# A change to a kernel

A Trainium2 kernel in raw Bass. Each change is traced through the code before it is run; then its result is given, and at the end why.

## The inputs

From the reference program:

~~~python
kernel_name = 'mk_adj_resnorm_d4_adj_r2_0249e4'
~~~

The reference program's inputs, by name, type and shape:

~~~text
x: float32 [8, 1024, 128]
adj: float32 [1024, 1024]
L0_gnn_weight: float32 [128, 128]
L0_gnn_bias: float32 [128]
L1_gnn_q: float32 [128, 128]
L1_gnn_k: float32 [128, 128]
L1_gnn_v: float32 [128, 128]
L2_gnn_g_w: float32 [257]
L2_gnn_g_b: float32 []
L2_gnn_weight: float32 [128, 128]
L2_gnn_bias: float32 [128]
L3_gnn_weight: float32 [3, 1, 128, 128]
L3_gnn_bias: float32 [1, 1, 128]
~~~

## The kernel

This version passes the check below. Parts that the changes do not touch are left out, as marked.

~~~python
import concourse.bass as bass
from concourse import mybir
from contextlib import ExitStack
import numpy as np
F32 = mybir.dt.float32
F16 = mybir.dt.float16
U32 = mybir.dt.uint32
ALU = mybir.AluOpType
ACT = mybir.ActivationFunctionType
AX = mybir.AxisListType
B, N, D = 8, 1024, 128
P = 128
C = N // P
# ... lines 14 to 18 left out
X_UP = 16.0
SUM_UP = 4096.0
SJ_UP = 1024.0
W_DOWN = 1.0 / 32
# ... lines 23 to 25 left out
LO_UP = 2048.0
# ... lines 27 to 31 left out
LN_ARG = (4, 4, 5, 4)
LN_LINKS = (5, 5, 6, 5)
DVE_COPIES = 1
END_PARTS = ((0, 6), (6, 8))
END = 4
L2_LINKS = 4
# ... lines 38 to 43 stand in the diff
    def __init__(self, eng, sem, b, per):
        self.eng, self.sem, self.base, self.per, self.n = eng, sem, b * per, per, 0
    def mark(self, ins):
# ... lines 47 to 57 left out
        self.x3, self.xq, self.gr, self.pq, self.u, self.outb, self.acc = x3, xq, gr, pq, u, outb, acc
def adj_resnorm(nc, x, adj, adj_t, w_first, w2, w3, rows, out):
    ctx = ExitStack()
    with ctx:
# ... lines 62 to 68 left out
        a_hi = sb("a_hi", [P, C, N], F16)
        a_lo = sb("a_lo", [P, C, N], F16)
# ... lines 71 to 87 left out
        x0 = sb("x0", [P, C, D])
        xmax, xpow, xinv, c_y0 = (sb(n_, [P, 1]) for n_ in ("xmax", "xpow", "xinv", "c_y0"))
        x0s = sb("x0s", [P, 2, C, D], F16)
# ... lines 91 to 95 left out
        vhis = (sb("vhi", [P, C, AVW], F16), sb("vhib", [P, C, AVW], F16))
        vhss = (sb("vhs", [P, C, AVW], F16), sb("vhsb", [P, C, AVW], F16))
        vlos = (sb("vlo", [P, C, D], F16), sb("vlob", [P, C, D], F16))
        att = sb("att", [P, RING, N])
        p_hi, p_lo = sb("p_hi", [P, RING, N], F16), sb("p_lo", [P, RING, N], F16)
        xas = (sb("xa", [P, C, D]), sb("xb1", [P, C, D]))
        qT, kT, w0_sb, v_sb, m_sb = (xas[1][:, j] for j in range(5))
        x2s = sb("x2s", [P, 2, C, D], F16)
# ... lines 104 to 112 left out
        xq = sb("xq", [P, 2, N], F16)
# ... lines 114 to 116 left out
        stats = sb("stats", [P, 5, C, 2, 3])
        pair = sb("pair", [P, C, 2])
        minus_half = sb("minus_half", [P, C])
# ... lines 120 to 125 stand in the diff
        row_bufs.append(x2s[:].rearrange("p a c d -> p (a c d)").bitcast(F32))
        r0 = ps("r0", [P, N])
        r1 = ps("r1", [P, N])
# ... lines 129 to 134 stand in the diff
        z_end = Stage(cd(att[:, 0]), x1T, p_hi[:, 0:2], cd(att[:, 1]), cd(att[:, 2]), cd(att[:, 3]), r1)
        names = ("w_in bc_in wq_in iu_ok x_in x1_in ident_ok const_ok m_cp w3_c m_mm w_max w_sum w_red w_ok wj_c "
                 "dg_mm dg_hi dg_lo adj_hi adj_lo adj_up deg_ok sc_ok b3_ok "
                 "norm_sq norm_r dis_ok x_a x_b x_h x_max x_sum x_st x_hi x_lo "
                 "y0_mm y0_hi y0_lo p0_mm e0_c e0 x1t_mm x1t_hi x1t_lo g_mm g_hi g_lo v_mm v_hi v_s v_lo "
                 "s_mm th ex pm ph pl av_mm e1a e1a_c x2_hi sj_c e1b "
                 "sj_l xx_mm xb_c xb_ok y2_mm y2_hi y2_lo rr_mm p2_mm l2_c x3t_mm x3t_hi x3t_lo "
                 "r_mm r_hi r_lo p_mm p_cp u_mm u_ok t_mm q_ok q_hi q_lo o_mm fa f_c stored").split()
        names += [f"ln{k_}{end}" for k_ in range(4) for end in ("", "_r", "_v", "_a")]
        S = {n_: sem(n_) for n_ in names}
# ... lines 145 to 147 left out
        def half(h):
            return slice(h * HALF, (h + 1) * HALF)
        def chunk(c):
            return slice(c * P, (c + 1) * P)
        def half_chunks(h):
            return slice(h * C // 2, (h + 1) * C // 2)
        def is_first(i, n):
            return isinstance(i, int) and i == n
# ... lines 156 to 164 left out
        def _(sp):
            for h in range(2):
                sp.dma_start(x0[:, half_chunks(h)], x[0][:, half_chunks(h)]).then_inc(S[("x_a", "x_b")[h]], 16)
            for c in range(C):
                sp.dma_start(adjT[:, c, :], adj_t[chunk(c)]).then_inc(adj_in[c], 16)
# ... lines 170 to 173 left out
            for c in range(C):
# ... lines 175 to 179 left out
                sp.dma_start(row_bufs[c % len(row_bufs)], adj[chunk(c)]).then_inc(row_in[c], 16)
            out_v = out.rearrange("b (c p) d -> b p c d", p=P)
            sp.wait_ge(S["e0"], 1)
            sp.dma_start(x0[:], x[2]).then_inc(S["x_in"], 16)
            for i in range(2, B):
                if i < B - 1:
                    sp.wait_ge(S["e0"], i + 1)
                    sp.dma_start(x0[:], x[i + 1]).then_inc(S["x_in"], 16)
# ... lines 188 to 191 left out
            for h, (first, end) in enumerate(END_PARTS):
                sp.wait_ge(S["ln3_v"], h + 1)
                sp.wait_ge(S["ln3_a"], B + h)
                sp.dma_start(out_v[B - 1][:, first:end], z_end.outb[:, first:end]).then_inc(S["stored"], 16)
            sp.wait_ge(S["stored"], 16 * (B + 1))
        @block.gpsimd
        def _(pool):
# ... lines 199 to 206 left out
            def norm_root(k_, b):
                pool.wait_ge(S[f"ln{k_}"], LN_LINKS[k_] * b + LN_ARG[k_])
# ... lines 209 to 219 left out
            for i in range(1, B - 1):
                norm_root(2, i - 1)
                if i >= 2:
                    norm_root(3, i - 2)
                norm_root(1, i)
# ... lines 225 to 231 stand in the diff
            norm_root(3, B - 3)
            norm_root(3, B - 2)
            for h, part in enumerate(END_PARTS):
                hc = slice(*part)
                pool.wait_ge(S["ln3"], LN_LINKS[3] * (B - 1) + LN_ARG[3] * (h + 1))
                nc.gpsimd.tensor_tensor(small[:, END, ROOT, hc], small[:, END, ARG, hc], minus_half[:, hc],
                                        ALU.pow).then_inc(S["ln3_r"], 1)
        @block.scalar
        def _(act):
            def copy(dst, src, scale=1.0, **more):
                return nc.scalar.activation(dst, src, ACT.Copy, scale=scale, **more)
            def x0_hi(b):
                act.wait_ge(S["x_st"], 5 * (b + 1))
                copy(x0s[:, 0], x0_of(b)[:], xinv[:]).then_inc(S["x_hi"], 1)
            def first_x0_hi(h):
                act.wait_ge(S["x_st"], 5)
                copy(x0s[:, 0, half_chunks(h)], x0[:, half_chunks(h)], xinv[:]).then_inc(S["x_hi"], 1)
            for c in range(C):
                act.wait_ge(adj_in[c], 16)
                if c < C - 1:
                    copy(a_hi[:, c], adjT[:, c], ADJ_UP).then_inc(S["adj_hi"], 1)
                else:
                    for h in range(2):
                        copy(a_hi[:, c, half(h)], adjT[:, c, half(h)], ADJ_UP).then_inc(S["adj_hi"], 1)
# ... lines 256 to 258 left out
                if c == 1:
                    act.wait_ge(S["m_mm"], 1)
                    copy(m_sb, m7[:, 2 * P:3 * P]).then_inc(S["m_cp"], 1)
            def scale_adj(first, last_):
                for c in range(first, last_):
                    act.wait_ge(S["adj_lo"], c + 1 if c < C - 1 else C + 1)
                    copy(adjT[:, c], adjT[:, c], LO_UP * P_UP).then_inc(S["adj_up"], 1)
            def degrees(first, last_):
                for c in range(first, last_):
                    act.wait_ge(row_in[c], 16)
                    copy(junk[:, c * N:(c + 1) * N] if c < C - 1 else last_junk, row_bufs[c % len(row_bufs)], accum_out=deg[:, c:c + 1]).then_inc(S["deg_ok"], 1)
# ... lines 270 to 275 left out
            def norm(k_, b, t, first, end=C):
                act.wait_ge(S[f"ln{k_}"], LN_LINKS[k_] * (b + 1))
# ... lines 278 to 282 left out
            def copy_x2(b):
# ... lines 284 to 287 left out
                copy(x2s[:, 0], xas[b % 2][:], X_UP).then_inc(S["x2_hi"], 1)
            def y2_hi(b, h):
                act.wait_ge(S["y2_mm"], 2 * b + h + 1)
                copy(yT[:, 0, half(h)], y2_src(b, h), Y2_DOWN).then_inc(S["y2_hi"], 1)
            def x3t_hi(z, b, h):
                act.wait_ge(S["x3t_mm"], 2 * b + h + 1)
                copy(z.xq[:, 0, half(h)], z.acc[:, half(h)], X_UP).then_inc(S["x3t_hi"], 1)
# ... lines 295 to 299 left out
            def p_copy(z, b):
                act.wait_ge(S["p_mm"], b + 1)
                copy(z.pq[:], cd(z.acc[:]), R_DOWN * Q_DOWN).then_inc(S["p_cp"], 1)
# ... lines 303 to 309 left out
            def y0_hi(b, h, src):
                act.wait_ge(S["y0_mm"], 2 * b + h + 1)
                copy(yT[:, 0, half(h)], src, Y0_DOWN).then_inc(S["y0_hi"], 1)
            def x1t_hi(b, src):
                for h in range(2):
                    act.wait_ge(S["x1t_mm"], 2 * b + h + 1)
                    copy(xts[b % 2][:, 0, half(h)], src[:, half(h)], X_UP).then_inc(S["x1t_hi"], 1)
            def g_hi(b, src):
                for h in range(2):
                    act.wait_ge(S["g_mm"], 2 * b + h + 1)
                    copy(gs[b % 2][:, 0, half(h)], src[:, half(h)], W_DOWN).then_inc(S["g_hi"], 1)
            def v_hi(b, src):
                for h in range(2):
                    act.wait_ge(S["v_mm"], 2 * b + h + 1)
                    copy(vhis[b % 2][:, half_chunks(h), 0:D], cd(src[:])[:, half_chunks(h)], W_DOWN).then_inc(S["v_hi"], 1)
            def v_whole(b, src):
# ... lines 326 to 331 stand in the diff
            def exponent(i, t):
                t8, s = i * C, t % RING
                act.wait_ge(S["s_mm"], t8 + t + 1)
                if RING <= t8 + t < FULL * C + RING:
# ... lines 336 to 342 stand in the diff
            def p_hi_part(i, t):
                t8, s = i * C, t % RING
                act.wait_ge(S["pm"], t8 + t + 1)
                act.wait_ge(S["av_mm"], max(t8 + t - RING + 1, FULL * C))
                copy(p_hi[:, s], att[:, s], 1.0 / LO_UP).then_inc(S["ph"], 1)
# ... lines 348 to 352 left out
            def start():
                scale_adj(0, 3)
                y0_hi(0, 0, r1[:, half(0)])
                y0_hi(0, 1, r1[:, half(1)])
                degrees(0, 3)
                x0_hi(1)
                for h in range(2):
                    act.wait_ge(S["dg_mm"], h + 1)
                    copy(d_hi[:, half(h)], r0[:, half(h)], 1.0 / ADJ_UP).then_inc(S["dg_hi"], 1)
                scale_adj(3, C)
                degrees(3, 6)
                act.wait_ge(S["p0_mm"], 2)
                y0_hi(1, 0, m7[:])
                norm(0, 0, xas[0], V_CHUNKS)
                x1t_hi(0, r1)
                degrees(6, 7)
                g_hi(0, r2)
                y0_hi(1, 1, av[:, 2])
                v_whole(0, r1)
                for t in range(C):
                    exponent(0, t)
                    if t == 5:
                        degrees(7, 8)
                    if t == 6:
                        norm(0, 1, xas[1], V_CHUNKS)
                x1t_hi(1, r0)
                g_hi(1, r1)
                v_whole(1, r0)
                for t in range(C):
                    exponent(1, t)
                    if t == 3:
                        norm(1, 0, xas[0], V_CHUNKS)
                        copy_x2(0)
                act.wait_ge(S["p0_mm"], 4)
                y2_hi(0, 0)
                x0_hi(2)
# ... lines 389 to 400 stand in the diff
                    act.wait_ge(S["y0_mm"], 2 * (i + 1))
                    x0_hi(i + 1)
                y2_hi(i - 1, 1)
                if not last:
                    bias_rows()
                act.wait_ge(S["p2_mm"], i)
                y0_hi(i + 1, 0, r1[:, half(0)])
                norm(2, i - 1, x3, V_CHUNKS)
                if last:
                    norm(3, i - 2, outb, 0, C // 2)
                    act.wait_ge(S["o_mm"], 2 * (i - 1))
                for h in range(2):
                    x3t_hi(z_all, i - 1, h)
                y0_hi(i + 1, 1, r1[:, half(1)])
                r_hi(z_all, i - 1, 0)
                if last:
                    act.wait_ge(S["q_lo"], 2 * (i - 1))
                p_copy(z_all, i - 1)
                r_hi(z_all, i - 1, 1)
                for h in range(2):
                    row_squares(i + 1, h)
                norm(1, i, xas[i % 2], V_CHUNKS)
                q_hi(z_all, i - 1, 0)
                if last:
                    norm(3, i - 2, outb, C // 2)
                copy_x2(i)
                q_hi(z_all, i - 1, 1)
                norm(0, i + 1, xas[(i + 1) % 2], V_CHUNKS)
# ... lines 429 to 435 stand in the diff
                front(i)
                back(i)
# ... lines 438 to 444 stand in the diff
                l_.then_inc(S["ln1_a"], 1)
# ... lines 446 to 456 stand in the diff
            act.wait_ge(S["p2_mm"], B - 1)
            for h in range(2):
                y2_hi(B - 1, h)
            act.wait_ge(S["o_mm"], 2 * (B - 2))
# ... lines 461 to 478 left out
            for h, (first, end) in enumerate(END_PARTS):
                act.wait_ge(S["ln3"], LN_LINKS[3] * (B - 1) + 2 * LN_ARG[3] + 1 + h)
# ... lines 481 to 485 left out
        def _(dve):
            tt = nc.vector.tensor_tensor
            ts = nc.vector.tensor_scalar
            stt = nc.vector.scalar_tensor_tensor
# ... lines 490 to 497 left out
            def ln_arg(k_, b, cs=slice(0, C), at=None, before=0):
                ch = Count(dve, S[f"ln{k_}"], b, LN_ARG[k_])
                ch.base, ch.n = LN_LINKS[k_] * b + before, 1
                ch.wait()
                at = k_ if at is None else at
                st, sm = stats[:, at, cs], small[:, at, :, cs]
                me, mo = st[:, :, 0, 1], st[:, :, 1, 1]
                tt(sm[:, 0], me, mo, ALU.subtract)
                ch.mark(stt(sm[:, 2], st[:, :, 0, 2], 0.0 if k_ == 3 else D * EPS, st[:, :, 1, 2], ALU.add, ALU.add))
                stt(sm[:, 4], me, -1.0, mo, ALU.mult, ALU.subtract)
                ch.wait()
                if k_ == 3:
                    stt(sm[:, 1], sm[:, 0], 0.25, sm[:, 0], ALU.mult, ALU.mult)
                    ch.link(stt(sm[:, 3], sm[:, 2], 1.0 / D, eps_deg[:, cs], ALU.mult, ALU.add))
                    ch.mark(tt(sm[:, ARG], sm[:, 3], sm[:, 1], ALU.add))
                else:
                    ch.link(stt(sm[:, 1], sm[:, 0], 0.25, sm[:, 0], ALU.mult, ALU.mult))
                    if k_ == 2:
                        ch.link(stt(sm[:, 3], sm[:, 2], 1.0 / D, sm[:, 1], ALU.mult, ALU.add))
                        ch.mark(tt(sm[:, ARG], sm[:, 3], dis2[:, cs], ALU.mult))
                    else:
                        ch.mark(stt(sm[:, ARG], sm[:, 2], 1.0 / D, sm[:, 1], ALU.mult, ALU.add))
                ch.end()
# ... lines 521 to 567 left out
            def first_x0_lo(h):
                hc = half_chunks(h)
# ... lines 570 to 656 left out
            def split_lo(dst, src, scale, hi, name, count):
                dve.wait_ge(S[name + "_hi"], count)
                stt(dst, src, scale, hi, ALU.mult, ALU.subtract).then_inc(S[name + "_lo"], 1)
            def y2_lo(b, h):
                split_lo(yT[:, 1, half(h)], y2_src(b, h), Y2_DOWN, yT[:, 0, half(h)], "y2", 2 * b + h + 1)
            def sums_read(b, src):
                dve.wait_ge(S["xx_mm"], b + 1)
                nc.vector.tensor_copy(xs[:, 0:3], src[:, 0:3]).then_inc(S["xb_c"], 1)
# ... lines 665 to 672 left out
            def l2_read(ch, b, src):
                dve.wait_ge(S["rr_mm"], b + 1)
                nc.vector.tensor_copy(tmp[:, 0], src[:, 0:P])
                ch.mark(tt(r2b[:], src[:, P:2 * P], b2_bc[:], ALU.add))
# ... lines 677 to 696 left out
            def u_part(z, b):
# ... lines 698 to 700 left out
                stt(z.u[:], cd(r2), c_u, b3_rows[:], ALU.mult, ALU.add).then_inc(S["u_ok"], 1)
            def q_part(z, b, h):
                hc = half_chunks(h)
# ... lines 704 to 713 left out
            def end_sum(b, h):
                hc = half_chunks(h)
                dve.wait_ge(S["o_mm"], 2 * b + h + 1)
                stt(u[:, hc], cd(r0[:])[:, hc], c_o, u[:, hc], ALU.mult, ALU.add).then_inc(S["fa"], 1)
            def row_sums(b):
                ch = Count(dve, S["e1a_c"], b, 2)
                dve.wait_ge(S["av_mm"], C * (b + 1))
# ... lines 721 to 726 left out
            def attention_residual(b, j):
                o = (j % 3) * AVW
                xa = xas[b % 2]
                return stt(xa[:, j], av[:, j // 3, o:o + D], rinv[:, j:j + 1], xa[:, j], ALU.mult, ALU.add)
            def sj_low():
                return tt(one_sj[:, :, 2], sj[:], one_sj[:, :, 1], ALU.subtract)
            def sj_step(ch, b, step, low=True):
                if step == 0:
                    dve.wait_ge(S["ln1_a"], b + 1 + is_first(b, B - 1))
                    dve.wait_ge(S["ln1_v"], b + 1 + is_first(b, B - 1))
                    ch.link(tt(tmp[:], xas[b % 2][:], row(wj_bc[:]), ALU.mult))
                if step == 1:
                    ch.link(nc.vector.tensor_reduce(sj[:], tmp[:], AX.X, ALU.add))
                    nc.vector.tensor_copy(one_sj[:, :, 1], sj[:])
                if step == 2:
                    ch.link(tt(tmp[:], xas[b % 2][:], row(wi_bc[:]), ALU.mult))
                    if low:
                        sj_low()
                if step == 3:
                    ch.link(nc.vector.tensor_reduce(sig[:], tmp[:], AX.X, ALU.add))
                    ch.link(ts(sig[:], sig[:], wr_gb[:, 1:2], None, ALU.add))
                    ch.end()
            def x2_lo(b):
                dve.wait_ge(S["x2_hi"], b + 1)
                stt(x2s[:, 1], xas[b % 2][:], X_UP, x2s[:, 0], ALU.mult, ALU.subtract).then_inc(S["e1b"], 1)
            def mask(i, t):
                t8, s = i * C, t % RING
                dve.wait_ge(S["ex"], t8 + t + 1)
                tt(att[:, s], att[:, s], adjT[:, t, :], ALU.mult).then_inc(S["pm"], 1)
            def p_lo_part(i, t):
                t8, s = i * C, t % RING
                dve.wait_ge(S["ph"], t8 + t + 1 - FULL * C)
                stt(p_lo[:, s], p_hi[:, s], -LO_UP, att[:, s], ALU.mult, ALU.add).then_inc(S["pl"], 1)
            def y0_lo(b, h, src):
                split_lo(yT[:, 1, half(h)], src, Y0_DOWN, yT[:, 0, half(h)], "y0", 2 * b + h + 1)
            def x1t_lo(b, src):
                for h in range(2):
                    split_lo(xts[b % 2][:, 1, half(h)], src[:, half(h)], X_UP, xts[b % 2][:, 0, half(h)], "x1t", 2 * b + h + 1)
            def g_lo(b, src):
                for h in range(2):
                    split_lo(gs[b % 2][:, 1, half(h)], src[:, half(h)], W_DOWN, gs[b % 2][:, 0, half(h)], "g", 2 * b + h + 1)
            def v_lo(b, src):
                for h in range(2):
                    hc = half_chunks(h)
                    split_lo(vlos[b % 2][:, hc], cd(src[:])[:, hc], W_DOWN, vhis[b % 2][:, hc, 0:D], "v", 2 * b + h + 1)
            class Rows:
                def __init__(self, b):
                    self.b, self.xa = b, xas[b % 2]
                    self.ch = Count(dve, S["e0_c"], 0, row_links(b + 1) - row_links(b))
                    self.ch.base = row_links(b)
                    self.scale = small[:, 4, 2, 0:1]
                def begin(self):
                    self.ch.link(ts(self.scale, c_y0[:], c_w0, None, ALU.mult))
                def y_half(self, h, src):
                    hc = half_chunks(h)
# ... lines 782 to 809 left out
            def start():
# ... lines 811 to 872 left out
                l_.then_inc(S["e1a"], 1)
                mask(1, 1)
                dve.wait_ge(S["e1a"], 1)
# ... lines 876 to 884 left out
                sj_ch = Count(dve, S["sj_c"], 0, 5)
# ... lines 886 to 891 left out
                sj_low().then_inc(S["sj_l"], 1)
                mask(1, 7)
                l2_ch = Count(dve, S["l2_c"], 0, L2_LINKS)
# ... lines 895 to 900 left out
                l2_read(l2_ch, 0, r0)
                l2_rank_one(l2_ch, z_all, 0)
                y2_lo(0, 1)
                return l2_ch
            def relu_residual(i):
                dve.wait_ge(S["fa"], 2 * (i - 1))
# ... lines 907 to 926 stand in the diff
                    if t == 3:
# ... lines 928 to 934 stand in the diff
            def back(i, l2_ch):
                last = i >= 2
                xa, xn = xas[i % 2], xas[(i + 1) % 2]
                sj_ch = Count(dve, S["sj_c"], i, 5)
                if last:
                    y2_lo(i - 1, 1)
# ... lines 941 to 957 left out
                l_.then_inc(S["e1a"], 1)
# ... lines 959 to 963 left out
                dve.wait_ge(S["e1a"], i + 1)
# ... lines 965 to 982 left out
                q_lo(z_all, i - 1, 1)
                for k_ in range(2):
# ... lines 985 to 1042 stand in the diff
            sums(B - 1)
            for h in range(2):
                x3t_lo(z_all, B - 2, h)
            sj_step(sj_ch, B - 1, 2, False)
            sj_step(sj_ch, B - 1, 3)
            for h in range(2):
# ... lines 1049 to 1055 stand in the diff
            ln_begin(2, B - 1, z_end.x3)
            u_part(z_all, B - 2)
            q_part(z_all, B - 2, 0)
# ... lines 1059 to 1076 left out
            dve.wait_ge(S["fa"], 2 * (B - 1))
            dve.wait_ge(S["stored"], 16 * (B - 2))
            stt(outb[:], u[:], 0.0, x3[:], ALU.max, ALU.add).then_inc(S["f_c"], 1)
# ... lines 1080 to 1083 left out
            def end_part(h, first, end):
                hc = slice(first, end)
                dve.wait_ge(S["o_mm"], 2 * B - 1 + h)
                stt(z.u[:, hc], cd((r1[:], r2)[h])[:, hc], c_o, z.u[:, hc], ALU.mult, ALU.add).then_inc(S["fa"], 1)
                dve.wait_ge(S["fa"], 2 * B - 1 + h)
                stt(z.outb[:, hc], z.u[:, hc], 0.0, z.x3[:, hc], ALU.max, ALU.add).then_inc(S["f_c"], 1)
                dve.wait_ge(S["f_c"], B + h)
                chunk_stats(END, z.outb, range(first, end)).then_inc(S["ln3"], 1)
# ... lines 1092 to 1107 left out
        def _(pe):
            mm = nc.tensor.matmul
# ... lines 1110 to 1116 left out
            mm(m7[:, 4:5], ones[:], xmax[:], start=True, stop=True).then_inc(S["x_sum"], 1)
            keep_busy(2)
            pe.wait_ge(S["wq_in"], 16)
            pe.wait_ge(S["x_st"], 1)
            mm(m7[:, 2 * P:3 * P], qT, kT, start=True, stop=True).then_inc(S["m_mm"], 1)
            pe.wait_ge(S["ident_ok"], 3)
            keep_busy(11)
            def split_product(dst, s_hi, s_lo, m_hi, m_lo, start, stop):
                mm(dst, s_hi, m_hi, start=start, stop=False, skip_group_check=True)
                mm(dst, s_hi, m_lo, start=False, stop=False, skip_group_check=True)
                return mm(dst, s_lo, m_hi, start=False, stop=stop, skip_group_check=True)
# ... lines 1128 to 1144 left out
            def laplacian_part(dst, src, h, first, end):
                for j in range(h * C // 2, (h + 1) * C // 2):
                    for m in range(first, end):
                        l_ = split_product(dst[:, chunk(j)], a_hi[:, m, chunk(j)], a_lo[:, m, chunk(j)],
                                           src[:, 0, chunk(m)], src[:, 1, chunk(m)], m == 0 and j == h * C // 2, m == C - 1)
                return l_
# ... lines 1151 to 1173 left out
            def loop_blocks():
                for h in range(2):
                    for m in range(h * C // 2, (h + 1) * C // 2):
                        dst = r0[:, chunk(m)]
                        mm(dst, ident_up[:], a_hi[:, m, chunk(m)], start=True, stop=False, skip_group_check=True)
                        mm(dst, ident_up[:], a_lo[:, m, chunk(m)], start=False, stop=False, skip_group_check=True)
# ... lines 1180 to 1195 stand in the diff
                            skip_group_check=True)
                l_.then_inc(S["xx_mm"], 1)
            def sums_w2(dst, b):
                pe.wait_ge(S["xb_ok"], b + 1)
                mm(dst[:, 0:P], xb[:, 0], w2_sb[:], start=True, stop=True)
                mm(dst[:, P:2 * P], xb[:, 1], w2_sb[:], start=True, stop=True).then_inc(S["rr_mm"], 1)
            def weights_sum(part, first, end):
                pe.wait_ge(S["w_max"], end)
                mm(m7[:, 3 * P:3 * P + end - first], ones[:], wmax[:, first:end], start=True, stop=True).then_inc(S["w_sum"], 1)
            for c in range(C):
                if c == 3:
                    weights_sum(0, 0, 3)
                if c in (0, C // 2):
                    pe.wait_ge(S["x_lo"], 1 + 2 * c // C)
# ... lines 1210 to 1222 left out
            def row_max_sum(b):
                pe.wait_ge(S["x_max"], b + 1)
                mm(m7[:, 4:5], ones[:], xmax[:], start=True, stop=True).then_inc(S["x_sum"], 1)
# ... lines 1226 to 1230 left out
            def g_product(b, dst):
                xt = xts[b % 2]
                for h in range(2):
                    pe.wait_ge(S["x1t_lo"], 2 * b + h + 1)
                    split_product(dst[:, half(h)], ms[:, 0], ms[:, 1], xt[:, 0, half(h)], xt[:, 1, half(h)],
                                  True, True).then_inc(S["g_mm"], 1)
            def v_product(b, dst):
                for h in range(2):
# ... lines 1239 to 1245 stand in the diff
                l_.then_inc(S["s_mm"], 1)
            def next_scores(i, t):
                pe.wait_ge(S["th"], i * C + t - 1)
# ... lines 1249 to 1260 stand in the diff
                vhi, vlo, vhs = vhis[i % 2], vlos[i % 2], vhss[i % 2]
                pe.wait_ge(S["pl"], (i - FULL) * C + t + 1)
                for j in range(C):
                    o = (j % 3) * AVW
                    acc = av[:, j // 3, o:o + D + 1]
                    mm(acc, p_hi[:, s, chunk(j)], vhi[:, t, 0:D + 1], start=(t == 0 and j % 3 == 0), stop=False,
                       skip_group_check=True)
                    mm(acc[:, 0:D], p_hi[:, s, chunk(j)], vlo[:, t, :], start=False, stop=False, skip_group_check=True)
                    l_ = mm(acc, p_lo[:, s, chunk(j)], vhs[:, t, 0:D + 1], start=False, stop=(t == C - 1),
                            skip_group_check=True)
                l_.then_inc(S["av_mm"], 1)
            def start():
# ... lines 1273 to 1278 left out
                pe.wait_ge(S["x_lo"], 3)
# ... lines 1280 to 1287 left out
                pe.wait_ge(S["g_lo"], 2)
# ... lines 1289 to 1293 left out
                pe.wait_ge(S["v_hi"], 2)
# ... lines 1295 to 1302 left out
                pe.wait_ge(S["th"], C - 1)
                x1_t(1, r0)
                attend(0, 5)
                pe.wait_ge(S["th"], C)
                g_product(1, r1)
                v_product(1, r0)
                pe.wait_ge(S["g_lo"], 4)
# ... lines 1310 to 1312 left out
                pe.wait_ge(S["v_hi"], 4)
# ... lines 1314 to 1317 left out
                pe.wait_ge(S["e1a"], 1)
# ... lines 1319 to 1324 left out
                pe.wait_ge(S["x_st"], 11)
                pe.wait_ge(S["e1b"], 1)
# ... lines 1327 to 1334 left out
                pe.wait_ge(S["th"], 2 * C)
                pe.wait_ge(S["sj_l"], 1)
                sum_x2(r0)
                adj_x2_part(0, 4, r0)
                adj_x2_part(0, 5, r0)
                attend(1, 6)
                sums_w2(r0, 0)
# ... lines 1342 to 1366 stand in the diff
                adj_x2(1)
                pe.wait_ge(S["e1a"], i)
                attend(i, 0)
                next_scores(i, 4)
                attend(i, 1)
# ... lines 1372 to 1398 stand in the diff
                    pe.wait_ge(S["x_lo"], i + 3)
                    adj_x0(0, 0, ahead)
                pe.wait_ge(S["y2_lo"], 2 * i)
                pe.wait_ge(S["th"], (i + 1) * C)
                project(r0, yT, w2s[:, 0], w2s[:, 1]).then_inc(S["p2_mm"], 1)
                pe.wait_ge(S["x_lo"], i + 3)
# ... lines 1405 to 1408 left out
                transpose_half(r0, x3, 0).then_inc(S["x3t_mm"], 1)
                pe.wait_ge(S["ln2_a"], i)
                transpose_half(r0, x3, 1).then_inc(S["x3t_mm"], 1)
                adj_x0(1, C - 3)
                pe.wait_ge(S["e1a"], i + 1)
                for h in range(2):
                    pe.wait_ge(S["x3t_lo"], 2 * (i - 1) + h + 1)
                    project_half(r2, xq, w3s[:, 0, 0], w3s[:, 0, 1], h).then_inc(S["r_mm"], 1)
                project(r0, xq, w3s[:, 1, 0], w3s[:, 1, 1]).then_inc(S["p_mm"], 1)
# ... lines 1418 to 1423 left out
                project_half(r2, xq, w3s[:, 2, 0], w3s[:, 2, 1], 1).then_inc(S["u_mm"], 1)
                laplacian_part(r0, rs, 0, C // 2, C).then_inc(S["t_mm"], 1)
                apply_laplacian(r0, rs, C // 2, C).then_inc(S["t_mm"], 1)
                pe.wait_ge(S["q_lo"], 2 * i - 1)
                laplacian_part(r0, xq, 0, 0, C // 2)
                pe.wait_ge(S["q_ok"], 2 * i)
                laplacian_part(r0, xq, 1, 0, C // 2)
                x1_t(i + 1, r1)
                pe.wait_ge(S["q_lo"], 2 * i)
                laplacian_part(r0, xq, 0, C // 2, C).then_inc(S["o_mm"], 1)
# ... lines 1434 to 1440 stand in the diff
                                       src[:, 0, chunk(m)], src[:, 1, chunk(m)], m == 0, m == C - 1)
                return l_
            def x3_t(z, b):
# ... lines 1444 to 1447 left out
            def r_product(z, b):
                for h in range(2):
                    pe.wait_ge(S["x3t_lo"], 2 * b + h + 1)
                    project_half(r2, z.xq, w3s[:, 0, 0], w3s[:, 0, 1], h).then_inc(S["r_mm"], 1)
            def p_product(z):
                project(z.acc, z.xq, w3s[:, 1, 0], w3s[:, 1, 1]).then_inc(S["p_mm"], 1)
            def u_product(z, b):
                pe.wait_ge(S["r_lo"], 2 * b + 1)
                project_half(r2, z.xq, w3s[:, 2, 0], w3s[:, 2, 1], 0)
                pe.wait_ge(S["r_lo"], 2 * b + 2)
                project_half(r2, z.xq, w3s[:, 2, 0], w3s[:, 2, 1], 1).then_inc(S["u_mm"], 1)
            start()
            back(1)
# ... lines 1461 to 1476 stand in the diff
            sums_w2(av[:, 2], B - 1)
            pe.wait_ge(S["e1a"], B + 1)
            r_product(z_all, B - 2)
# ... lines 1480 to 1482 left out
            apply_laplacian(r0, rs, 0, C // 2).then_inc(S["t_mm"], 1)
# ... lines 1484 to 1489 left out
            last_chunk(r0, rs, C // 2, C).then_inc(S["t_mm"], 1)
# ... lines 1491 to 1495 left out
            for h in range(2):
                apply_laplacian(r0, xq, h * C // 2, (h + 1) * C // 2).then_inc(S["o_mm"], 1)
            pe.wait_ge(S["q_lo"], 2 * B)
            for h, (first, end) in enumerate(END_PARTS):
                if h == 1:
                    pe.wait_ge(S["u_ok"], B)
                apply_laplacian((r1, r2)[h], z_end.xq, first, end).then_inc(S["o_mm"], 1)
# ... lines 1503 to 1529 left out
~~~

## The check

Each version is built for the chip and then run in the instruction-level simulator with its race detector on. The run must end, and the outputs must be finite and agree with the reference within bounds. A version can fail by a data race, a semaphore race, a deadlock, NaN or inf, wrong values, a read of memory that it has not written, or a refusal by the build. The simulator fills memory that was never written with NaN and refuses most reads of bytes that still belong to an earlier tile. The race detector takes semaphore waits and drains, with what follows from them, as order. Queue order serves between TensorE's matmuls and transposes, except in the row-tile case below; on another engine it does not order a compute instruction's write after an earlier compute instruction's read, whatever the distance. It also counts as data races, when nothing orders them, two engines on one PSUM bank and 32-partition quadrant, reads included; two matmuls from different row tiles of one tiling mode into one bank and quadrant; and two Pool instructions in which different Q7 cores both read or both write the same 16 partitions, the cores being counted from each operand's start partition. A wait on an engine's compute instruction covers its earlier compute instructions. Most reads of SBUF or PSUM bytes last written under another tensor's name are refused, padding included.

## Change 1, to the kernel above

~~~diff
--- before.py
+++ after.py
@@ -38,6 +38,7 @@
 V_CHUNKS = 5
 AVW = 130
 FULL = 2
+END_FULL = C - 3
 RING = 4
 AHEAD = 3
 class Count:
@@ -120,6 +121,7 @@
         small = sb("small", [P, 5, 8, C])
         rsum, rinv = sb("rsum", [P, 9]), sb("rinv", [P, C])
         v_full = [t[:].rearrange("p r n -> p (r n)").bitcast(F32)[:, 0:C * AVW].rearrange("p (c d) -> p c d", c=C) for t in (p_hi, p_lo)]
+        v_end = x0[:].rearrange("p c d -> p (c d)")[:, 0:(C - END_FULL) * AVW].rearrange("p (c d) -> p c d", d=AVW)
         junk = att[:].rearrange("p r n -> p (r n)").bitcast(F16)
         last_junk = u[:].rearrange("p c d -> p (c d)").bitcast(F16)[:, 0:N]
         row_bufs = [t[:].rearrange("p c d -> p (c d)") for t in (pq, u, tmp)]
@@ -129,6 +131,12 @@
         av = ps("av", [P, 3, HALF])
         m7 = ps("m7", [P, HALF])
         r2 = av[:].rearrange("p a n -> p (a n)")[:, 0:N]
+        def is_full(i, t):
+            return isinstance(i, int) and (i < FULL or (i == B - 1 and t >= END_FULL))
+        def scores_at(i, t):
+            if i >= 2 and t == 0:
+                return r2
+            return (r1, r0)[(t + (i != 1)) % 2]
         def cd(ap):
             return ap.rearrange("p (c d) -> p c d", c=C)
         z_all = Stage(x3, xq, rs, pq, u, outb, r0)
@@ -225,7 +233,7 @@
                 row_root(i + 1)
                 norm_root(0, i + 1)
             for h in range(2):
-                pool.wait_ge(S["ln1"], LN_LINKS[1] * (B - 1) + LN_ARG[1] * (h + 1))
+                pool.wait_ge(S["ln1"], LN_LINKS[1] * (B - 1 + h) + LN_ARG[1])
                 inverse_root(small[:, 1, ROOT, half_chunks(h)], small[:, 1, ARG, half_chunks(h)]).then_inc(S["ln1_r"], 1)
             norm_root(2, B - 2)
             norm_root(2, B - 1)
@@ -326,6 +334,9 @@
                 for h in range(2):
                     act.wait_ge(S["v_mm"], 2 * b + h + 1)
                     copy(v_full[b][:, half_chunks(h), 0:D], cd(src[:])[:, half_chunks(h)], W_DOWN / LO_UP).then_inc(S["v_hi"], 1)
+            def v_whole_end(src):
+                act.wait_ge(S["v_mm"], 2 * B)
+                copy(v_end[:, :, 0:D], cd(src[:])[:, END_FULL:], W_DOWN / LO_UP).then_inc(S["v_hi"], 1)
             def v_scaled(b):
                 act.wait_ge(S["v_hi"], 2 * (b + 1))
                 copy(vhss[b % 2][:, :, 0:D], vhis[b % 2][:, :, 0:D], 1.0 / LO_UP).then_inc(S["v_s"], 1)
@@ -336,7 +347,7 @@
                     act.wait_ge(S["av_mm"], t8 + t - RING + 1)
                 elif t8 + t >= RING:
                     act.wait_ge(S["pl"], t8 + t - RING + 1 - FULL * C)
-                dst = (r1, r0)[(t + (i == 0)) % 2]
+                dst = scores_at(i, t)
                 nc.scalar.activation(att[:, s], dst[:], ACT.Tanh, scale=c_tanh).then_inc(S["th"], 1)
                 act.wait_ge(S["th"], t8 + t + 1)
                 nc.scalar.activation(att[:, s], att[:, s], ACT.Exp, scale=TANH_CAP).then_inc(S["ex"], 1)
@@ -389,12 +400,15 @@
             def front(i):
                 for t in range(C):
                     exponent(i, t)
-                    if t >= 1:
+                    if t == 0 and i == B - 1:
+                        v_scaled(i)
+                    if t >= 1 and not is_full(i, t - 1):
                         p_hi_part(i, t - 1)
                     if t == 5 and i < B - 1:
                         act.wait_ge(S["p0_mm"], 2 * (i + 1))
                         y2_hi(i - 1, 0)
-                p_hi_part(i, C - 1)
+                if not is_full(i, C - 1):
+                    p_hi_part(i, C - 1)
             def back(i):
                 last = i >= 2
                 if last:
@@ -429,7 +443,10 @@
                 x1t_hi(i + 1, r1)
                 g_hi(i + 1, r2)
                 v_hi(i + 1, r1)
-                v_scaled(i + 1)
+                if i == B - 2:
+                    v_whole_end(r1)
+                else:
+                    v_scaled(i + 1)
             start()
             back(1)
             for i in range(2, B - 1):
@@ -438,7 +455,7 @@
             front(B - 1)
             xa = xas[(B - 1) % 2]
             def last_norm(h):
-                act.wait_ge(S["ln1"], LN_LINKS[1] * (B - 1) + 2 * LN_ARG[1] + 1 + h)
+                act.wait_ge(S["ln1"], LN_LINKS[1] * (B + h))
                 for j in range(h * C // 2 + C // 4, (h + 1) * C // 2):
                     l_ = nc.scalar.activation(xa[:, j], xa[:, j], ACT.Identity, scale=small[:, 1, ROOT, j:j + 1],
                                               bias=small[:, 1, SHIFT, j:j + 1])
@@ -446,11 +463,11 @@
             def last_x2(h):
                 act.wait_ge(S["ln1_v"], B + h)
                 act.wait_ge(S["ln1_a"], B + h)
-                copy(x2s[:, 0, half_chunks(h)], xa[:, half_chunks(h)], X_UP).then_inc(S["x2_hi"], 1)
+                copy(x0s[:, 0, half_chunks(h)], xa[:, half_chunks(h)], X_UP).then_inc(S["x2_hi"], 1)
             y2_hi(B - 2, 0)
-            y2_hi(B - 2, 1)
             last_norm(0)
             last_x2(0)
+            y2_hi(B - 2, 1)
             last_norm(1)
             last_x2(1)
             norm(2, B - 2, x3, V_CHUNKS)
@@ -907,20 +924,23 @@
                 if i > 2:
                     dve.wait_ge(S["stored"], 16 * (i - 2))
                 stt(outb[:], u[:], 0.0, x3[:], ALU.max, ALU.add).then_inc(S["f_c"], 1)
-            def front(i):
+            def front(i, sj_ch):
                 nxt = i < B - 1
                 l2_ch = Count(dve, S["l2_c"], i - 1, L2_LINKS)
-                sums_read(i - 1, m7)
+                mask(i, 0)
+                sums_read(i - 1, m7 if nxt else av[:, 2])
                 if nxt:
                     x0_scale_read(i + 1)
                 sums(i - 1)
-                mask(i, 0)
-                l2_read(l2_ch, i - 1, m7)
+                if nxt:
+                    sj_step(sj_ch, i - 1, 3)
+                l2_read(l2_ch, i - 1, m7 if nxt else av[:, 2])
                 if nxt:
                     x0_scales(i + 1)
                 for t in range(1, C):
                     mask(i, t)
-                    p_lo_part(i, t - 1)
+                    if not is_full(i, t - 1):
+                        p_lo_part(i, t - 1)
                     if t == 4:
                         dve.wait_ge(S["f_c"], i - 1)
                         l2_rank_one(l2_ch, z_all, i - 1)
@@ -928,7 +948,8 @@
                         relu_residual(i)
                     if t == 5 and nxt:
                         y2_lo(i - 1, 0)
-                p_lo_part(i, C - 1)
+                if not is_full(i, C - 1):
+                    p_lo_part(i, C - 1)
                 if nxt:
                     x0_lo(i + 1)
                 return l2_ch
@@ -985,58 +1006,67 @@
                     sj_step(sj_ch, i, k_)
                 x1t_lo(i + 1, r1)
                 sj_step(sj_ch, i, 2)
+                g_lo(i + 1, r2)
                 end_sum(i - 1, 0)
-                g_lo(i + 1, r2)
                 v_lo(i + 1, r1)
                 if i + 2 < B:
                     x0_max(i + 2)
+                else:
+                    sj_step(sj_ch, i, 3)
+                    dve.wait_ge(S["x_lo"], B + 1)
+                    nc.vector.memset(v_end[:, :, D:D + 1], 1.0 / LO_UP)
                 end_sum(i - 1, 1)
-                sj_step(sj_ch, i, 3)
-            back(1, start())
+                return sj_ch
+            sj_ch = back(1, start())
             for i in range(2, B - 1):
-                back(i, front(i))
-            front(B - 1)
+                sj_ch = back(i, front(i, sj_ch))
+            front(B - 1, None)
             xa = xas[(B - 1) % 2]
             dve.wait_ge(S["f_c"], B - 2)
             ln_stats(3, B - 3, outb)
             row_sums(B - 1)
-            def last_arg(h):
+            def last_residual(h):
                 for j in range(h * C // 2, (h + 1) * C // 2):
                     l_ = attention_residual(B - 1, j)
                 l_.then_inc(S["e1a"], 1)
+            def last_stats(h):
                 dve.wait_ge(S["e1a"], B + h)
                 chunk_stats(1, xa, range(h * C // 2, (h + 1) * C // 2)).then_inc(S["ln1"], 1)
-                ln_arg(1, B - 1, half_chunks(h), None, LN_ARG[1] * h)
             def last_norm(h):
                 dve.wait_ge(S["ln1_r"], B + h)
                 shift(small[:, 1, :, half_chunks(h)]).then_inc(S["ln1"], 1)
-                dve.wait_ge(S["ln1"], LN_LINKS[1] * (B - 1) + 2 * LN_ARG[1] + 1 + h)
+                dve.wait_ge(S["ln1"], LN_LINKS[1] * (B + h))
                 for j in range(h * C // 2, h * C // 2 + C // 4):
                     l_ = ts(xa[:, j], xa[:, j], small[:, 1, ROOT, j:j + 1], small[:, 1, SHIFT, j:j + 1], ALU.mult, ALU.add)
                 l_.then_inc(S["ln1_v"], 1)
             def last_x2_lo(h):
                 hc = half_chunks(h)
                 dve.wait_ge(S["x2_hi"], B + h)
-                stt(x2s[:, 1, hc], xa[:, hc], X_UP, x2s[:, 0, hc], ALU.mult, ALU.subtract).then_inc(S["e1b"], 1)
-            last_arg(0)
-            last_arg(1)
+                stt(x0s[:, 1, hc], xa[:, hc], X_UP, x0s[:, 0, hc], ALU.mult, ALU.subtract).then_inc(S["e1b"], 1)
+            last_residual(0)
+            last_stats(0)
+            ln_arg(1, B - 1, half_chunks(0))
+            last_residual(1)
+            last_norm(0)
+            last_stats(1)
+            last_x2_lo(0)
+            ln_arg(1, B - 1, half_chunks(1), None, LN_LINKS[1])
             y2_lo(B - 2, 0)
-            last_norm(0)
             y2_lo(B - 2, 1)
             last_norm(1)
-            last_x2_lo(0)
-            last_x2_lo(1)
             l2_ch = Count(dve, S["l2_c"], B - 2, L2_LINKS)
             l2_ch.n = 2
             l2_row(l2_ch, z_all)
+            last_x2_lo(1)
             l2_end(l2_ch, z_all, B - 2)
             ln_begin(2, B - 2, x3)
             sj_ch = Count(dve, S["sj_c"], B - 1, 5)
             for k_ in range(2):
                 sj_step(sj_ch, B - 1, k_)
             ln_shift(2, B - 2)
+            dve.wait_ge(S["ln2"], LN_LINKS[2] * (B - 1))
+            sj_low().then_inc(S["sj_l"], 1)
             ln_norm(2, B - 2, x3)
-            sj_low().then_inc(S["sj_l"], 1)
             y2_lo(B - 1, 0)
             y2_lo(B - 1, 1)
             sums_read(B - 1, av[:, 2])
@@ -1049,7 +1079,7 @@
                 r_lo(z_all, B - 2, h)
             l2_ch = Count(dve, S["l2_c"], B - 1, L2_LINKS)
             l2_read(l2_ch, B - 1, av[:, 2])
-            dve.wait_ge(S["pl"], C * (B - FULL))
+            dve.wait_ge(S["av_mm"], C * B)
             l2_rank_one(l2_ch, z_end, B - 1)
             l2_row(l2_ch, z_end)
             l2_end(l2_ch, z_end, B - 1)
@@ -1180,16 +1210,17 @@
                         l_ = mm(dst, ident_up[:], ident_up[:], start=False, stop=True, skip_group_check=True)
                     l_.then_inc(S["dg_mm"], 1)
             def adj_x2_part(b, part, dst=None):
+                xs2 = x0s if is_first(b, B - 1) else x2s
                 h, m0 = part // 4, 2 * (part % 4)
                 if part == 4 and dst is None:
                     pe.wait_ge(S["y2_lo"], 2 * b + 1)
                 dst = m7[:] if dst is None else dst[:, half(h)]
                 for m in range(m0, m0 + 2):
-                    l_ = split_product(dst, x2s[:, 0, m], x2s[:, 1, m], a_hi[:, m, half(h)], a_lo[:, m, half(h)],
+                    l_ = split_product(dst, xs2[:, 0, m], xs2[:, 1, m], a_hi[:, m, half(h)], a_lo[:, m, half(h)],
                                        m == 0, m == C - 1)
                 if part % 4 == 3:
                     l_.then_inc(S["y2_mm"], 1)
-            def sum_x2(dst):
+            def sum_x2(dst, x2s=x2s):
                 for j in range(C):
                     mm(dst[:, 0:3], x2s[:, 0, j], one_sj[:, j], start=(j == 0), stop=False, skip_group_check=True)
                     l_ = mm(dst[:, 0:2], x2s[:, 1, j], one_sj[:, j, 0:2], start=False, stop=(j == C - 1),
@@ -1239,7 +1270,7 @@
                     project_half(dst, xts[b % 2], vs[:, 0], vs[:, 1], h).then_inc(S["v_mm"], 1)
             def scores(i, t):
                 xt, g = xts[i % 2], gs[i % 2]
-                dst = (r1, r0)[(t + (i == 0)) % 2]
+                dst = scores_at(i, t)
                 for h in range(2):
                     l_ = split_product(dst[:, half(h)], xt[:, 0, chunk(t)], xt[:, 1, chunk(t)],
                                        g[:, 0, half(h)], g[:, 1, half(h)], True, True)
@@ -1249,12 +1280,13 @@
                 scores(i, t)
             def attend(i, t):
                 s = t % RING
-                if i < FULL:
-                    pe.wait_ge(S["v_hi"], 2 * (i + 1))
+                if is_full(i, t):
+                    vf = v_full[i][:, t] if i < FULL else v_end[:, t - END_FULL]
+                    pe.wait_ge(S["v_hi"], 2 * (i + 1) + (i == B - 1))
                     pe.wait_ge(S["pm"], i * C + t + 1)
                     for j in range(C):
                         o = (j % 3) * AVW
-                        l_ = mm(av[:, j // 3, o:o + D + 1], att[:, s, chunk(j)], v_full[i][:, t, 0:D + 1],
+                        l_ = mm(av[:, j // 3, o:o + D + 1], att[:, s, chunk(j)], vf[:, 0:D + 1],
                                 start=(t == 0 and j % 3 == 0), stop=(t == C - 1), skip_group_check=True)
                     l_.then_inc(S["av_mm"], 1)
                     return
@@ -1342,25 +1374,49 @@
                 adj_x2_part(0, 6, r0)
                 attend(1, 7)
                 adj_x2_part(0, 7, r0)
+            def last_front():
+                i = B - 1
+                pe.wait_ge(S["e1b"], i)
+                pe.wait_ge(S["y2_lo"], 2 * (i - 1))
+                adj_x2_part(i - 1, 0)
+                pe.wait_ge(S["th"], i * C + 1)
+                sum_x2(av[:, 2])
+                pe.wait_ge(S["fa"], 2 * (i - 1))
+                next_scores(i, 2)
+                sums_w2(av[:, 2], i - 1)
+                next_scores(i, 3)
+                adj_x2_part(i - 1, 1)
+                next_scores(i, 4)
+                pe.wait_ge(S["l2_c"], L2_LINKS * (i - 1) + 1)
+                pe.wait_ge(S["e1a"], i)
+                attend(i, 0)
+                next_scores(i, 5)
+                attend(i, 1)
+                next_scores(i, 6)
+                attend(i, 2)
+                adj_x2_part(i - 1, 2)
+                next_scores(i, 7)
+                for t in range(3, C):
+                    attend(i, t)
+                adj_x2_part(i - 1, 3)
+                pe.wait_ge(S["th"], (i + 1) * C)
+                for part in range(4, 8):
+                    adj_x2_part(i - 1, part, r0)
             def front(i):
-                nxt = i < B - 1
                 def adj_x2(part):
                     if part == 0:
                         pe.wait_ge(S["l2_c"], L2_LINKS * (i - 1) + 1)
                     adj_x2_part(i - 1, part)
                 pe.wait_ge(S["v_lo"], 2 * (i + 1 - FULL))
-                scores(i, 0)
-                pe.wait_ge(S["fa"], 2 * (i - 1))
                 scores(i, 1)
-                if nxt:
-                    pe.wait_ge(S["y2_lo"], 2 * (i - 1))
-                    row_max_sum(i + 1)
+                pe.wait_ge(S["y2_lo"], 2 * (i - 1))
+                row_max_sum(i + 1)
                 pe.wait_ge(S["e1b"], i)
                 pe.wait_ge(S["y2_lo"], 2 * (i - 1))
                 sum_x2(m7)
+                pe.wait_ge(S["fa"], 2 * (i - 1))
                 next_scores(i, 2)
-                if nxt:
-                    pe.wait_ge(S["x_st"], 5 * (i + 1) + 1)
+                pe.wait_ge(S["x_st"], 5 * (i + 1) + 1)
                 sums_w2(m7, i - 1)
                 next_scores(i, 3)
                 adj_x2(0)
@@ -1372,27 +1428,17 @@
                 adj_x2(2)
                 next_scores(i, 5)
                 attend(i, 2)
-                if nxt:
-                    adj_x2(3)
+                adj_x2(3)
                 next_scores(i, 6)
                 attend(i, 3)
                 next_scores(i, 7)
                 attend(i, 4)
-                if nxt:
-                    adj_x2(4)
-                    attend(i, 5)
-                    for part in range(5, 8):
-                        adj_x2(part)
-                    attend(i, 6)
-                    attend(i, 7)
-                else:
-                    attend(i, 5)
-                    attend(i, 6)
-                    attend(i, 7)
-                    adj_x2(3)
-                    pe.wait_ge(S["th"], (i + 1) * C)
-                    for part in range(4, 8):
-                        adj_x2_part(i - 1, part, r0)
+                adj_x2(4)
+                attend(i, 5)
+                for part in range(5, 8):
+                    adj_x2(part)
+                attend(i, 6)
+                attend(i, 7)
             def back(i):
                 ahead = 2 * is_first(i, 1)
                 if ahead:
@@ -1434,7 +1480,17 @@
                 pe.wait_ge(S["u_ok"], i)
                 g_product(i + 1, r2)
                 v_product(i + 1, r1)
-                laplacian_part(r0, xq, 1, C // 2, C).then_inc(S["o_mm"], 1)
+                laplacian_part(r0, xq, 1, C // 2, 5)
+                pe.wait_ge(S["g_lo"], 2 * (i + 2))
+                scores(i + 1, 0)
+                if i == B - 2:
+                    laplacian_part(r0, xq, 1, 5, 6)
+                    pe.wait_ge(S["v_lo"], 2 * (B - FULL))
+                    pe.wait_ge(S["v_hi"], 2 * B + 1)
+                    scores(B - 1, 1)
+                    laplacian_part(r0, xq, 1, 6, C).then_inc(S["o_mm"], 1)
+                else:
+                    laplacian_part(r0, xq, 1, 5, C).then_inc(S["o_mm"], 1)
             def last_chunk(dst, src, first, end):
                 for m in range(first, end):
                     l_ = split_product(dst[:, chunk(C - 1)], a_hi[:, m, chunk(C - 1)], a_lo[:, m, chunk(C - 1)],
@@ -1461,16 +1517,19 @@
             for i in range(2, B - 1):
                 front(i)
                 back(i)
-            front(B - 1)
+            last_front()
+            pe.wait_ge(S["e1b"], B)
+            adj_x2_part(B - 1, 0, r1)
+            adj_x2_part(B - 1, 1, r1)
             pe.wait_ge(S["y2_lo"], 2 * (B - 1))
-            pe.wait_ge(S["th"], C * B)
             project(r0, yT, w2s[:, 0], w2s[:, 1]).then_inc(S["p2_mm"], 1)
-            for first in (0, 2):
-                pe.wait_ge(S["e1b"], B + first // 2)
-                for part in (first, first + 1, first + 4, first + 5):
-                    adj_x2_part(B - 1, part, r1)
+            adj_x2_part(B - 1, 4, r1)
+            adj_x2_part(B - 1, 5, r1)
+            pe.wait_ge(S["e1b"], B + 1)
+            for part in (2, 3, 6, 7):
+                adj_x2_part(B - 1, part, r1)
             pe.wait_ge(S["sj_l"], 2)
-            sum_x2(av[:, 2])
+            sum_x2(av[:, 2], x0s)
             x3_t(z_all, B - 2)
             pe.wait_ge(S["y2_lo"], 2 * B)
             project(r1, yT, w2s[:, 0], w2s[:, 1]).then_inc(S["p2_mm"], 1)
~~~

### Trace

1. Hunks in order.
 - `END_FULL = C - 3` = 5.
 - `v_end`: a [P,3,130] fp32 view over the first 390 of x0's 1024 elements.
 - `is_full` and `scores_at`: for i>=2, t=0 goes to r2 (av banks 0-1); other tiles go to r1/r0 by parity.
 - Pool: the ln1 wait for half h is now 5(B-1+h)+4.
 - Act: `v_whole_end` (third v_hi of B-1), `exponent` dst, `front` skips, and `v_whole_end` in place of `v_scaled` at i=6. `last_norm` waits ln1 >= 5(B+h), `last_x2` writes x0s, `y2_hi` is reordered.
 - DVE: front order, sj step 3 moved, back memset, the tail reordered, `av_mm` wait in place of `pl`.
 - PE: `adj_x2_part` and `sum_x2` on x0s, `scores_at`, `attend` full, `last_front`, score 0 (and 1 for B-1) hoisted into back, tail reordered.

2. Score parity. Before: (r1,r0)[(t+(i==0))%2]. After: (t+(i!=1))%2. For i=0 both give t+1. For i=1 both give t. For i>=2, t=1 gives r1, t=2 r0, t=3 r1, t=7 r1. So score 1 in r1 follows score 0 in r2.

3. r2 as score 0: is av bank 0-1 free? In back(i), `g_product(i+1, r2)` fills r2 and `g_lo(i+1, r2)` reads it on DVE. The PE waits `g_lo` >= 2(i+2), which is exactly both halves of b=i+1. `split_lo` waits on g_hi, so Act's reads are finished too. The next write to r2 is `attend(i,0)`. Mid front waits there on the printed `e1a` >= i, and `next_scores(i,4)` has by then waited th >= 8i+3, so the tanh of t=0 is done. In `last_front`, `next_scores(i,2)` waits th >= 8i+1, which covers score 0. Those banks are clear.

4. r0 in back. The last laplacian writes r0 (o_mm), then `end_sum(i-1,1)` reads it and increments fa. `scores(i,2)` into r0 waits `fa` >= 2(i-1) in front(i). For front(i), fa after back(i-1) is 2(i-1): `end_sum(b=i-2)` twice per back, with backs 1..i-1. That closes it. In `back`, `laplacian_part(r0, xq, 1, 5, C)` splits a loop over j then m: start is only set at m==0 and stop at m==7, so splitting m 4..8 into 4..5 and 5..8 keeps the accumulation. No group between touches r0.

5. r1 for score 1. Mid front begins with `wait v_lo >= 2(i+1-FULL)` and then `scores(i,1)` into r1, which held v. v_lo waits v_hi per half, so both readers are done. `v_scaled` reads vhis, not r1. For B-1, back(6) waits v_lo >= 12 and v_hi >= 17: v_hi counts 2 per b, 16 through b=7, plus `v_whole_end` = 17. `v_lo` for b=2..7 gives 12. Both values are exact.

6. Does the hoist deadlock? PE in back(6) holds the final o_mm after score 1, which waits DVE's v_lo(7). On DVE, before v_lo come `g_lo` and `end_sum(i-1, 0)`, the latter waiting o_mm >= 2(i-1)+1, the half-0 o_mm issued earlier at `laplacian_part(r0, xq, 0, C // 2, C)`. Then v_lo, then `end_sum(i-1,1)`. g_lo now precedes `end_sum 0`, and it needs only g_mm and g_hi. r0's half 0 is one bank (512 fp32), half 1 the other, so `end_sum` of half 0 does not share a bank with PE's half 1. No cycle appears. Act order: g_hi, v_hi, `v_whole_end`, with v_mm >= 16 reached by `v_product(7)`. Clear.

7. x0 as `v_end`. Who last used x0? The DMA of x[i+1] runs for i=2..6, so x[7] arrives after e0 >= 7 and is read by DVE's `x0_max(7)`, `x0_hi(7)`, the DVE x0_lo(7), and the Rows of batch 7 (`residual`, left out). Act's `v_whole_end` writes v_end after v_mm 16, and v_mm(7) depends on x1t(7), which depends on the norm of xas[1], which depends on the residual reading x0. `x0_lo(7)` sits in front(6) on DVE, earlier than that residual in DVE order and waited through x1t_lo by PE. DVE's memset has its own wait `x_lo >= B + 1` = 9: x_lo gives 2 for batch 0 (first_x0_lo), then 1 each, 9 for batch 7. PE waits `x_lo >= i + 3` = 9 at i=6, consistent. For the memset's write-after-read against the residual on the same engine, the residual feeds ln0 stats whose waits on DVE pass before. It writes columns D only (128), strided, and the Act copy writes 0:D, so they are disjoint.

8. Is the memset ordered before PE's `attend(7,5..7)`? attend waits v_hi >= 17 and pm >= 7*8+t+1. The memset has no increment, but pm from `mask(7,t)` is a later DVE instruction, and a wait on an engine's compute instruction covers its earlier compute instructions. The `1.0/LO_UP` scale matches the row-sum column for unscaled att. fp32 lhsT and rhs, as in v_full, are legal.

9. Attend full for t=5..7 in B-1: accumulator start is at t=0 of the split form, and stop falls at t=7. The split path's last stop is `t == C-1`, never met there. att for t=5,6,7 sits in slots 1,2,3. Nothing overwrites att slots 1-3 until z_end use; `dve.wait_ge(S["av_mm"], C * B)` replaces the pl wait. cd(att[:,0]) as z_end.x3 is slot 0, last read by p_lo(4) on DVE and p_hi(4) on Act. z_end's x1T is unseen; p_hi[:,0:2] is reached later, after av_mm. Clear.

10. exponent ring waits for i=7: t=0..7, `pl >= t8+t-RING+1-16`. t=7 needs pl of t=3: 56+7-3-16=44, and pl reaches 40+5=45 in total. The highest need, t=7, is 44. No later pl wait remains except `attend` at (7-2)*8+t+1 with t<=4, at most 45. `p_hi_part` waits av_mm up to t=4, which is fine. ph total is 45, and p_lo for t<=4 waits up to 45.

11. `v_scaled(7)` moved to Act front after exponent(7,0). It increments v_s. The PE split path must be ordered after `v_scaled` for vhs; the printed lines show `pe.wait_ge(S["pl"], ...)` in attend, and pl(7,0) needs ph(7,0), issued on Act after exponent(7,1), hence after v_scaled. A wait on ph covers earlier Act work. Ordered.

12. ln1 counts at B-1. LN_LINKS[1]=5: stats 1, ln_arg marks 2..4, shift 5. Base 35. The code order is last_stats(0) -> 36, ln_arg(h0) to 39 (Count.wait with n=1 waits 36), Pool waits 5*7+4=39. Then `last_norm(0)` shift -> 40, Act and DVE wait 40. `last_stats(1)` comes after the shift and after DVE's own wait on 40, giving 41; ln_arg before=5 takes base 40, to 44; Pool waits 44; shift 45. No wait can be met by the wrong increment. ln1_r >= 8 and 9 match.

13. x2_hi, e1b and x0s. `last_x2` waits ln1_v and ln1_a, then writes x0s, whose last readers are PE `adj_x0` of batch 7 in back(6); th, e1a(8) and av_mm of later PE work precede. DVE `last_x2_lo(0)` now follows `last_stats(1)`, needing x2_hi >= 8 from Act `last_x2(0)`, preceded there by `y2_hi(B-2,0)` (y2_mm 13) and `last_norm(0)`. y2_mm 13 is part 3 in `last_front`, before the r0 parts. No dependence on DVE's `y2_lo(B-2,0)`: part 4 with dst r0 skips that wait. Act's `y2_hi(B-2,1)` after needs y2_mm 14 from PE, which needs only th 64. Fine.

14. m7 between parts: part 0 in `last_front` waits y2_lo >= 12, after DVE front's previous m7 readers. `sum_x2(av[:,2])` waits th >= 57; av bank 2 was last read by DVE's row_sums and residual of batch 6, already done through x1t. `sums_read` uses av[:,2] and `sums_w2` waits xb_ok. `attend(7,0)` waits l2_c >= 4*6+1=25, the mark on the tt after tensor_copy in `l2_read`, so av bank 2 is free. DVE order is mask(7,0), sums_read, and no sj step 3 since back(6) did it.

15. Tail PE: e1b >= 8 then parts 0,1 into r1 (half 0), whose last score t=7 was waited by th 64. `project(r0, yT…)` waits y2_lo 14; r0's parts 4-7 were read by y2_hi and y2_lo. Parts 4,5 write r1 half 1, then e1b >= 9. yT is rewritten by `y2_hi(B-1)` only after p2_mm >= 7. y2_mm for B-1 fires at part 3 then part 7, in order. DVE's `last_x2_lo(1)` sits after `l2_row`, needing Act `last_x2(1)`, which needs `last_norm(1)` on DVE, earlier. `l2_end(B-2)` needs p2_mm; PE has issued that before e1b 9. No cycle.

16. `sj_low` moved before `ln_norm`, after a wait `ln2 >= 4th link count`, LN_LINKS[2]*(7)=42; `ln_shift(2,6)` is the last increment of batch 6 and brings ln2 to 42. It writes one_sj[:,:,2], read by PE `sum_x2(av[:,2], x0s)` after sj_l >= 2. sj and one_sj[:,:,1] come from sj_step 1; the tensor_copy into one_sj[:,:,1] carries no link. sj_low reads it on DVE. The ln_shift instruction issued after it carries the ln2 increment, so the wait covers the copy. For batches 1 to 6, step 2 waits via `ch.link`.

17. sj step 3 moved to front in mid batches: Count sj_c base 5i carries on the passed `sj_ch`, and for i=1 back returns it. `sig` is produced before `l2_rank_one` uses it. In mid front, tmp is read by step 3's reduce, then `l2_read` writes `tmp[:,0]`. The waits of step 3's links order that. Step 2 wrote tmp in back, with no tmp writer printed between.

18. Weighing: counts for v_hi, pl, ln1, x_lo, fa and l2_c all match, and no cycle emerges. The riskiest new access is `v_end` over x0, closed by `x_lo >= B + 1` and `v_hi >= 2*B+1`. The residue of doubt lies in left-out bodies (`sums`, `x0_max`, `l2_row`). The forecast is that the version passes.

Verdict before the run: it passes the check (chance of passing: 73 in 100).

### Result

The version failed with a data race.

~~~text
PsumBankConflict: PSUM bank conflict (core 0): DVE READ(r1) and the earlier Activation READ(r1) both use PSUM bank 3, partitions 0-31, and nothing orders them: the earlier instruction is Activation instruction #551 and engine DVE is only synchronized with Activation instructions through #550.
Prior Instruction I-1262 : ACT Activation wait:S[v_mm]>=16 out=[dt.float32@x0_set:[[1024, 128], [130, 3], [1, 128]]] in=[dt.float32@r1_set+640:[[1024, 128], [1, 384]], 0, 0.0000152587890625, 0] func=ActivationFunctionType.Copy  update:S[v_hi]++1
Current Instruction I-3381 : DVE TensorScalarPtr wait:S[v_hi]>=16 out=[dt.float16@vlob_set+512:[[1024, 128], [1, 512]]] in=[dt.float32@r1_set+512:[[1024, 128], [1, 512]], 0.03125, dt.float16@vhib_set+520:[[1040, 128], [130, 4], [1, 128]]] op0=AluOpType.mult reverse0=False op1=AluOpType.subtract reverse1=False apply_transpose=False is_tensor_scalar_addr=False is_scalar_tensor_tensor=True is_tensor_tensor_scan=False negate_second_output=False  update:S[v_lo]++1
~~~

## Trying a fix

The message names two reads of `r1`: Act I-1262, `v_whole_end`, starts at column 640 and runs 384 columns; DVE I-3381, the second half of `v_lo(7, r1)`, reads columns 512 to 1023. Both lie in PSUM bank 3. `v_hi(7)` gives the increments that bring `v_hi` to 15 and 16, and the added `v_whole_end` gives 17. DVE waits for only `2 * b + h + 1` = 16, so it may read while Act's third copy still runs. The new call of `v_whole_end(r1)` set this off, since `v_scaled` read no PSUM. PE already waits for 17 before score 1. A repair can put DVE's second-half read after the third copy. Half 0 lies in the other bank and can keep 15. Raising the wait keeps Act's order and both copies.

~~~diff
--- before.py
+++ after.py
@@ -786,5 +786,6 @@
                 for h in range(2):
                     hc = half_chunks(h)
-                    split_lo(vlos[b % 2][:, hc], cd(src[:])[:, hc], W_DOWN, vhis[b % 2][:, hc, 0:D], "v", 2 * b + h + 1)
+                    split_lo(vlos[b % 2][:, hc], cd(src[:])[:, hc], W_DOWN, vhis[b % 2][:, hc, 0:D], "v",
+                             2 * b + h + 1 + h * is_first(b, B - 1))
             class Rows:
                 def __init__(self, b):
~~~

For batch 7 the second half now waits for 17, which only `v_whole_end` completes, so the two reads of bank 3 are ordered. Act reaches that copy after `v_mm` 16 and needs nothing from the waiting DVE instruction, and PE issues `v_product` before it waits for `v_lo`, so no cycle arises. Increment counts stay as they were. The remaining risk is a second fault hidden behind this one, likely in the reordered tail or around a left-out body such as `sums`. Chance of passing: 77 in 100.

The patched version passed the check.

The passing run confirms that the wait for 17 orders the two reads of `r1`'s second bank and hid no second fault that the check finds; the patched version was not run on a chip. The patch cures the fault and keeps all of the change. It gives up only the overlap of DVE's half-1 `v_lo` with Act's third copy.

## Why change 1 failed

The deciding rule is in the check's text and on the PSUM page of the Trainium skill: two engines on one bank and 32-partition quadrant conflict, reads included. Before the change, `v_hi` 16 covered Act's last read of that batch's v product in `r1`.

On a chip. The harm comes when the reads overlap: the same skill page measured ScalarE-read with VectorE-read collisions raising the hardware error, with mostly wrong data. This kernel was not run there, but the 16th increment can release DVE just as Act reaches the third copy, so the reads can overlap.

The trace in hindsight. Step 5 fell short: "v_lo waits v_hi per half, so both readers are done" holds for the mid fronts, but for batch 7 `v_whole_end`, which the same step counted as the 17th, still reads `r1` after `v_hi` 16. The step checked PE's waits of 12 and 17 against the counts, never DVE's 16. Step 6 listed "g_hi, v_hi, `v_whole_end`" and tested that order only for a cycle; the banks it compared were those of `r0`, not the bank of `r1` that `v_whole_end` and `v_lo` both read.

Printed code showed it: the `v_lo` count `2 * b + h + 1`, and the `v_whole_end` source slice beginning at chunk 5, inside the half whose `v_lo` waits 16. Step 18's "counts for v_hi, ... all match" was false for this pair, and its riskiest access, `v_end` over x0, was not the one that failed. Step 3 also has a false detail that did not matter: in the mid front `next_scores(i, 4)` comes after `attend(i, 0)`, and it is `next_scores(i, 2)`, with its wait for `th` >= 8i+1, that covers the tanh of t=0. Step 16's "4th link count" is a slip too: 42 is the sixth and last link of batch 6, as that step's own product and its account of `ln_shift(2,6)` say.

To carry over. When a change adds a PSUM reader, find what orders it against every other engine's access to the same bank and quadrant, because two reads conflict as well. Where it increments an existing semaphore, recheck the count in each wait that is meant to cover it.
